# A change to a kernel

A Trainium2 kernel in raw Bass. Each change is traced through the code before it is run; then its result is given, and at the end why.

## The inputs

From the reference program:

~~~python
kernel_name = 'mk_early_fusion_d1_tok_img2048_r4_c209aa'
~~~

The reference program's inputs, by name, type and shape:

~~~text
x: float32 [8, 192, 64, 2]
txt: float32 [8, 128, 512]
L0_tok_log_dt: float32 [192]
L0_tok_B_ri: float32 [192, 64, 2]
L0_tok_inv_A_real: float32 [192, 64]
L0_tok_A_imag: float32 [192, 64]
L0_attn_Wq: float32 [512, 512]
L0_attn_Wk: float32 [512, 128]
L0_attn_Wv: float32 [512, 128]
L0_attn_Wo: float32 [512, 512]
L0_ffn_w1: float32 [2048, 512]
L0_ffn_b1: float32 [2048]
L0_ffn_w2: float32 [512, 2048]
L0_ffn_b2: float32 [512]
~~~

## The kernel

This version passes the check below. Parts that the changes do not touch are left out, as marked.

~~~python
from contextlib import ExitStack
import numpy as np
import concourse.bass as bass
from concourse import mybir
from concourse.alu_op_type import AluOpType as ALU
ACT = mybir.ActivationFunctionType
AX = mybir.AxisListType
F32 = mybir.dt.float32
BF16 = mybir.dt.bfloat16
P = 128
BATCH, TOK, TXT, D = 8, 192, 128, 512
SEQ = TOK + TXT
# ... lines 13 to 15 left out
INNER = 2048
KC = D // P
IC = INNER // P
LV = 8
ROWS = TOK // 2
ROUND = 12582912.0
# ... lines 22 to 57 left out
def state_space_tables(nc, env, x, log_dt, B_ri, inv_A, A_imag, masks_d, cols):
    colA, colA2, colB, colB2, colY1, colY2, C1, C2 = cols
    HN = 2 * NS
    with ExitStack() as ctx:
        sb = lambda n, s, d=F32: ctx.enter_context(nc.sbuf_tensor(n, s, d))
        sem = lambda n: ctx.enter_context(nc.semaphore(n))
# ... lines 64 to 141 left out
        def _(dve):
# ... lines 143 to 150 left out
            ts(whole[:, :], whole[:, :], -126.0, ROUND, ALU.max, ALU.add)
            ch.wait()
            ts(whole[:, :], whole[:, :], ROUND, None, ALU.subtract)
            ch.wait()
            stt(rest[:, :], whole[:, :], -LN2_A, logs[:, :], ALU.mult, ALU.add)
            ts(power[:, :], whole[:, :], 127.0, None, ALU.add)
            ch.wait()
            stt(rest[:, :], whole[:, :], -LN2_B, rest[:, :], ALU.mult, ALU.add)
# ... lines 159 to 161 left out
            for inv_factorial in (1 / 720.0, 1 / 120.0, 1 / 24.0, 1 / 6.0, 0.5, 1.0):
                ch.wait()
                stt(poly[:, :], poly[:, :], inv_factorial, rest[:, :], ALU.add, ALU.mult)
            ch.wait()
            stt(exps[:, :], poly[:, :], 1.0, power[:, :].bitcast(F32), ALU.add, ALU.mult)
# ... lines 167 to 180 left out
            ts(S(K1), S(W), INV2PI, ROUND, ALU.mult, ALU.add)
            ch.wait()
            ts(S(K1), S(K1), ROUND, None, ALU.subtract)
            ch.wait()
            stt(S(T0), S(K1), -PI_A, S(W), ALU.mult, ALU.add)
            ch.wait()
            stt(S(T0), S(K1), -PI_B, S(T0), ALU.mult, ALU.add)
            ch.wait()
            stt(S(T0), S(K1), -PI_C, S(T0), ALU.mult, ALU.add)
# ... lines 190 to 192 left out
            def wrap(o, a, t):
                ts(t, a, ROUND, ROUND, ALU.add, ALU.subtract)
                ch.wait()
                tt(o, a, t, ALU.subtract)
                ch.wait()
            wrap(level[:, 0, :], S(U), S(K1))
            ts(S(T1), S(U), 0.25, None, ALU.add)
            ch.wait()
            ts(S(K1), S(T1), ROUND, ROUND, ALU.add, ALU.subtract)
            ch.wait()
            ts(S(U), level[:, 0, :], 1.0, None, ALU.mult)
            nc.vector.tensor_tensor(S(T1), S(T1), S(K1), ALU.subtract).then_inc(s_turn, 1)
# ... lines 205 to 214 left out
            ts(cs[:, :, :, :], sn[:, :, :, :], 0.25, None, ALU.add)
            ts(tmp[:, :, :, :], sn[:, :, :, :], ROUND, ROUND, ALU.add, ALU.subtract)
            ch.wait()
            nc.vector.tensor_tensor(sn[:, :, :, :], sn[:, :, :, :], tmp[:, :, :, :], ALU.subtract).then_inc(s_turn, 1)
            dve.wait_ge(s_turn, 2)
            ts(tmp[:, :, :, :], cs[:, :, :, :], ROUND, ROUND, ALU.add, ALU.subtract)
            ch.wait()
            nc.vector.tensor_tensor(cs[:, :, :, :], cs[:, :, :, :], tmp[:, :, :, :], ALU.subtract).then_inc(s_turn, 1)
            dve.wait_ge(s_exp, 2)
            stt(S(EM), S(E1), 1.0, S(TH), ALU.add, ALU.mult)
# ... lines 225 to 232 left out
            tt(S(D2), S(D2), S(K1), ALU.add)
            ch.wait()
            stt(S(RE), S(SH), -2.0, S(EM), ALU.mult, ALU.add)
# ... lines 236 to 242 left out
            tt(S(T1), S(T1), S(T0), ALU.subtract)
            stt(S(GI), S(GI), -1.0, S(K1), ALU.mult, ALU.subtract)
# ... lines 245 to 255 left out
            tt(S(GR), S(T0), S(K1), ALU.subtract)
            tt(S(GI), S(BR), S(BI), ALU.add)
# ... lines 258 to 279 left out
            tt(YY[:, :, 0, :], kt(q0), kt(q1), ALU.subtract)
            tt(YY[:, :, 1, :], kt(q1), kt(q0), ALU.subtract)
            ts(q2, q2, -1.0, None, ALU.mult)
            ch.wait()
            tt(YY[:, :, 2:4, :], twice(q2), twice(sn[:, 0]), ALU.subtract)
# ... lines 285 to 308 left out
def state_space_rows(nc, env, cols, hrows):
# ... lines 310 to 312 left out
    with ExitStack() as ctx:
        sb = lambda n, s, d=F32: ctx.enter_context(nc.sbuf_tensor(n, s, d))
        sem = lambda n: ctx.enter_context(nc.semaphore(n))
# ... lines 316 to 332 left out
        def _(dve):
            for c in range(NCH):
# ... lines 335 to 342 left out
                nc.vector.tensor_tensor(va[:, s], va[:, s], vb[:, s], ALU.add).then_inc(s_sum, 1)
                dve.wait_ge(s_m1, 2 * c + 2)
                dve.wait_ge(s_m2, 2 * c + 2)
                nc.vector.tensor_tensor(wa[:, s], wa[:, s], wb[:, s], ALU.add).then_inc(s_sum, 1)
                for j, (full, hi, lo) in enumerate(((va, vh, vl), (wa, wh, wl))):
# ... lines 348 to 351 left out
                    nc.vector.tensor_tensor(lo[:, s], full[:, s].rearrange("p h a b -> p h (a b)"), hi[:, s], ALU.subtract).then_inc(s_lo, 1)
# ... lines 353 to 404 left out
    for slot in range(2):
        body(slot, 0, slot)
    with engine.Fori(1, count // 2) as i:
        for slot in range(2):
# ... lines 409 to 422 left out
def weights(nc, env, Wq, Wk, Wv, Wo, w1, b1, w2, b2, txt, hrows):
    with ExitStack() as ctx:
        sb = lambda n, s, d=F32: ctx.enter_context(nc.sbuf_tensor(n, s, d))
        sem = lambda n: ctx.enter_context(nc.semaphore(n))
# ... lines 427 to 506 left out
        def _(dve):
            for i, (w, src, hi, lo) in enumerate(SPL):
                dve.wait_ge(s_hi, i + 1)
                nc.vector.tensor_tensor(lo, src, hi, ALU.subtract).then_inc(s_lo, 1)
            for u in range(U):
                dve.wait_ge(s_row[u % RING], 16 * (u // RING + 1))
                nc.vector.tensor_reduce(sizes[:, u // 16, u % 16:u % 16 + 1], wrow[:, u % RING, :], AX.X, ALU.add,
# ... lines 514 to 520 left out
            nc.vector.tensor_reduce(total[:, :], sizes[:, :, :], AX.X, ALU.add).then_inc(s_total, 1)
# ... lines 522 to 535 left out
def project(nc, env, hrows, qscr, kscr):
    NT = 3
    with ExitStack() as ctx:
        sb = lambda n, s, d=F32: ctx.enter_context(nc.sbuf_tensor(n, s, d))
        sem = lambda n: ctx.enter_context(nc.semaphore(n))
# ... lines 541 to 561 left out
        def _(sp):
            sp.wait_ge(s_clear, 1)
            def load(n, i, slot):
                if not isinstance(n, int) or n >= 2:
                    sp.wait_ge(s_z, n - 1)
                sp.dma_start(X[:, slot, 0:2, :], hrows[n, 0:2 * P, :].rearrange("(t p) d -> p t d", p=P)).then_inc(s_x[slot], 16)
                sp.dma_start(X[0:64, slot, 2, :], hrows[n, 2 * P:SEQ, :]).then_inc(s_x[slot], 16)
# ... lines 569 to 581 left out
            load(0, 0, 0)
            load(1, 0, 1)
            store(0, 0, 0)
            load(2, 1, 0)
            store(1, 0, 1)
            load(3, 1, 1)
            with sp.Fori(1, BATCH // 2 - 1) as i:
                for slot in range(2):
                    store(2 * i + slot, i, slot)
                    load(2 * i + slot + 2, i + 1, slot)
# ... lines 592 to 596 left out
        def _(dve):
# ... lines 598 to 600 left out
            def body(n, i, slot):
# ... lines 602 to 610 left out
                nc.vector.tensor_scalar(ve[:, :], mv[:, :, 1], 1e-5, None, ALU.add).then_inc(s_ve, 1)
                dve.wait_ge(s_rs, n + 1)
                if not isinstance(n, int) or n >= 1:
                    dve.wait_ge(s_t, KC * n)
                for t in range(NT):
                    z = nc.vector.tensor_scalar(Z[:, t, :], X[:, slot, t, :], mv[:, t, 0:1], rstd[:, t:t + 1], ALU.subtract, ALU.mult)
                z.then_inc(s_z, 1)
                for k in range(KC):
                    dve.wait_ge(s_zh, KC * n + k + 1)
                    nc.vector.tensor_tensor(zl[:, slot, k, :], psT[k % 2][:, 0:SEQ], zh[:, slot, k, :], ALU.subtract).then_inc(s_zl, 1)
                for u in range(UN):
# ... lines 622 to 624 left out
                    if not (isinstance(n, int) and n == 0 and u < 2):
# ... lines 626 to 632 left out
        def _(pool):
            pool.wait_ge(s_zc, 1)
            def body(n, i, slot):
                pool.wait_ge(s_ve, n + 1)
                nc.gpsimd.tensor_tensor(rstd[:, :], ve[:, :], half[:, :], ALU.pow).then_inc(s_rs, 1)
                for u in range(UN):
# ... lines 639 to 641 left out
                    if not (isinstance(n, int) and n == 0 and u == 0):
                        pool.wait_ge(s_rl, UN * n + u)
                    nc.gpsimd.tensor_tensor(rot[0:r, 0, 0, :], m[0:r, b, 0, :], m[0:r, b, 1, :], ALU.subtract).then_inc(s_rot, 1)
                    nc.gpsimd.tensor_tensor(rot[0:r, 0, 1, :], m[0:r, b, 2, :], m[0:r, b, 3, :], ALU.add).then_inc(s_rot, 1)
                    pool.wait_ge(s_rh, UN * n + u + 1)
                    nc.gpsimd.tensor_tensor(parts[0:r, u % 2, 1], rot[0:r, 0], parts[0:r, u % 2, 0], ALU.subtract).then_inc(s_rl, 1)
            batch_pairs(pool, body)
        @block.scalar
        def _(act):
            def body(n, i, slot):
                for k in range(KC):
                    act.wait_ge(s_t, KC * n + k + 1)
                    if k == 0 and (not isinstance(n, int) or n >= 2):
# ... lines 655 to 657 left out
                for u in range(UN):
# ... lines 659 to 661 left out
                    if not isinstance(n, int) or n >= 1 or u == 2:
# ... lines 663 to 668 left out
        def _(pe):
            def body(n, i, slot):
                pe.wait_ge(s_z, n + 1)
                for k in range(KC):
                    if not (isinstance(n, int) and n == 0 and k < 2):
# ... lines 674 to 680 left out
                H, L = zh[:, slot], zl[:, slot]
                for u in range(UN):
                    r = P if u < 2 else 64
                    b = (3 * slot + u) % 2
                    if not (isinstance(n, int) and n == 0 and u < 2):
                        pe.wait_ge(s_m, 4 * (UN * n + u) - 4)
                    for eo in range(2):
                        w = (lambda t, k: t[:, k, u, eo, :]) if u < 2 else (lambda t, k: t[:, k, 0, eo, :])
                        wh, wl = (env["wqh"], env["wql"]) if u < 2 else (env["wkh"], env["wkl"])
                        for k in range(KC):
                            o = psE[2 * b + eo][0:r, 0:SEQ]
                            nc.tensor.matmul(o, w(wh, k), H[:, k, :], start=(k == 0), stop=False)
                            nc.tensor.matmul(o, w(wh, k), L[:, k, :], start=False, stop=False)
                            last = nc.tensor.matmul(o, w(wl, k), H[:, k, :], start=False, stop=(k == KC - 1))
                    last.then_inc(s_qk, 1)
                if not isinstance(n, int) or n >= 1:
                    pe.wait_ge(s_vout, n)
                for t, (r, p0) in enumerate(((P, 0), (P, 0), (64, 0), (64, 64))):
# ... lines 699 to 701 left out
                    for k in range(KC):
                        nc.tensor.matmul(o, H[:, k, tok], env["wvh"][:, k, :], start=(k == 0), stop=False)
                        nc.tensor.matmul(o, H[:, k, tok], env["wvl"][:, k, :], start=False, stop=False)
# ... lines 705 to 707 left out
def attention(nc, env, hrows, qscr, kscr, mscr, h1):
    NT = 3
    BODY, TAIL = 5 * KV, 1 + 6 + KC + NT
    with ExitStack() as ctx:
        sb = lambda n, s, d=F32: ctx.enter_context(nc.sbuf_tensor(n, s, d))
        sem = lambda n: ctx.enter_context(nc.semaphore(n))
# ... lines 714 to 746 left out
        def first(n, k=1):
            return isinstance(n, int) and n < k
# ... lines 749 to 756 left out
        last = lambda n: isinstance(n, int) and n == BATCH - 1
# ... lines 758 to 761 left out
        def _(sp):
            sp.wait_ge(s_zero, 7)
            def load(n, i, slot):
                q, km, ke = qs[slot], kmax[slot], kexp[slot]
                if not first(n, 2):
                    sp.wait_ge(s_free, uses(n - 1, 0))
                    sp.wait_ge(s_hst[slot], 32 * i)
                qv = qscr[n].rearrange("h r e p t -> (r e p) h t")
                kv = kscr[n].rearrange("h r e p t -> (r e p) h t")
                for dst, src in ((q[0:32], qv), (q[32:48], qv[0:16]), (km[0:16], kv[0:16]), (km[16:48], kv),
                                 (ke[0:16], kv[0:16]), (ke[16:48], kv)):
                    sp.dma_start(dst, src).then_inc(s_in[slot], 16)
                sp.dma_start(X[:, slot, 0:2, :], hrows[n, 0:2 * P, :].rearrange("(t p) d -> p t d", p=P)).then_inc(s_in[slot], 16)
                sp.dma_start(X[0:64, slot, 2, :], hrows[n, 2 * P:SEQ, :]).then_inc(s_in[slot], 16)
            def rows(n, i, slot):
                sp.wait_ge(s_free, uses(n - 1, BODY + 1 + (START if first(n) else 0)))
# ... lines 778 to 786 left out
            load(0, 0, 0)
            load(1, 0, 1)
            rows(0, 0, 0)
            for slot in range(2):
                rows(slot + 1, (slot + 1) // 2, 1 - slot)
                store(slot, 0, slot)
                load(slot + 2, 1, slot)
            with sp.Fori(1, BATCH // 2 - 1) as i:
                for slot in range(2):
                    rows(2 * i + slot + 1, i + slot, 1 - slot)
                    store(2 * i + slot, i, slot)
                    load(2 * i + slot + 2, i + 1, slot)
# ... lines 799 to 821 left out
        def _(pe):
            def bank(n, j):
                if not (isinstance(n, int) and uses(n, j) < 2):
# ... lines 825 to 852 left out
            def scores(n, g, slot):
                q, k = qs[slot], kexp[slot]
                for pair in range(2):
                    u = 2 * (KV * n + g) + pair
                    if not (first(n) and g == 0):
# ... lines 858 to 866 left out
            def scores2(n, half, slot):
                q, k = qs[slot], kexp[slot]
                if not (first(n) and half == 0):
# ... lines 870 to 877 left out
            def values(n, g, n_slot):
                if not (first(n) and g == 0):
# ... lines 880 to 941 left out
        def _(act):
            def exps(n, g):
                for pair in range(2):
                    act.wait_ge(s_kk, 2 * (KV * n + g) + pair + 1)
                    if pair == 0 and not (first(n) and g < 2):
                        act.wait_ge(s_pv, KV * n + g - 1)
                    nc.scalar.activation(prob[:, g % 2, 2 * pair:2 * pair + 2, :], psS[pair][:, :, :], ACT.Exp, scale=DK ** -0.5).then_inc(s_exp, 1)
            def out(n, g):
                act.wait_ge(s_pv, KV * n + g + 1)
                if g == 0 and not first(n):
                    act.wait_ge(s_use, uses(n - 1, BODY + 7))
                nc.scalar.copy(O[:, g, 0:SEQ], psO[:, 0:SEQ]).then_inc(s_o, 1)
            def body(n, i, slot):
                for g in range(KV):
                    if g % 4 == 0:
                        act.wait_ge(s_k2, 2 * n + g // 4 + 1)
                        if not first(n):
# ... lines 959 to 970 left out
        def _(dve):
# ... lines 972 to 988 left out
            def split_maxima(n, b):
# ... lines 990 to 994 left out
                nc.vector.tensor_tensor(mh[:, :, 1, :], mx[:, :, :], mh[:, :, 0, :], ALU.subtract)
                nc.vector.tensor_tensor(mh2[:, 1, :], mx2[:, :], mh2[:, 0, :], ALU.subtract).then_inc(s_mt, 1)
                split.end()
                o = bank(n, b)[:, :].bitcast(BF16)
                if not (isinstance(n, int) and n < 0):
# ... lines 1000 to 1002 left out
            def place_values(n, slot):
                if not first(n, 2):
# ... lines 1005 to 1009 left out
            def body(n, i, slot):
                if not last(n):
                    for g in range(KV):
                        maxima(n, 5 * g, g)
                    split_maxima(n, BODY)
                    place_values(n + 1, 1 - slot)
                j = tail_at(n)
                norm.begin(n)
                for half in range(2):
                    for t in range(NT):
                        r = P if t < 2 else 64
                        o = bank(n, j)[0:r, :].rearrange("p (h c) -> p h c", c=2 * DK)
                        j += 1
                        norm.link(nc.vector.reciprocal(rinv[0:r, half, t, :], o[:, :, DK]))
                        norm.wait()
                        nc.vector.tensor_tensor(att[0:r, t, 256 * half:256 * half + 256].rearrange("p (h d) -> p h d", d=DK),
                                                o[:, :, 0:DK], spread(rinv[0:r, half, t, :], 2, DK), ALU.mult).then_inc(s_free, 1)
                norm.end()
                for k in range(KC):
                    o = bank(n, j)
                    j += 1
                    dve.wait_ge(s_ah, KC * n + k + 1)
                    nc.vector.tensor_tensor(al[:, k, :], o[:, 0:SEQ], ah[:, k, :], ALU.subtract).then_inc(s_free, 1)
                for t in range(NT):
                    r = P if t < 2 else 64
                    o = bank(n, j)
                    j += 1
                    nc.vector.tensor_tensor(X[0:r, slot, t, :], o[0:r, :], X[0:r, slot, t, :], ALU.add).then_inc(s_free, 1)
            for g in range(KV):
                maxima(-1, START + 5 * g, g)
            split_maxima(-1, START + BODY)
            dve.wait_ge(s_clear, 7)
            place_values(0, 0)
            over_batches(dve, body)
def feed_forward(nc, env, h1, out):
    TILES = BATCH * SEQ // P
    Q4 = INNER // 512
    with ExitStack() as ctx:
        sb = lambda n, s, d=F32: ctx.enter_context(nc.sbuf_tensor(n, s, d))
        sem = lambda n: ctx.enter_context(nc.semaphore(n))
        H = sb("H", [P, 2, D])
        z, hb = sb("z3", [P, D]), sb("hb", [P, 2, D])
        gate = sb("gate3", [P, 1])
        stats, mv = sb("stats3", [P, 6]), sb("mv3", [P, 2])
        sc1, sc2 = sb("sc1", [P, 16]), sb("sc2", [P, 2, 16])
        sg1, sg2 = sb("sg1", [P, 2]), sb("sg2", [P, 2])
        az, ag, ss = sb("az", [P, 1]), sb("ag", [P, 2]), sb("ss", [P, 2])
        xq, gq = sb("xq", [P, 2, KC, P], BF16), sb("gq", [P, 2, IC, P], BF16)
        g = sb("g", [P, 2, INNER])
        junk = sb("junk", [P, INNER], BF16)
        y = sb("y", [P, 2, D])
        NUMBERS = (-0.5, -1.0, 1e-5, 1e-6, 1.0 / INNER, D ** -0.5, INNER ** -0.5)
        expo = sb("expo", [P, len(NUMBERS)])
        ROOT, INVERT, EPS_LN, EPS_RMS, PER_INNER, BY_D, BY_INNER = (expo[:, j:j + 1] for j in range(len(NUMBERS)))
        psX = ctx.enter_context(nc.psum_tensor("psX", [P, KC, P], F32))
        psH = [ctx.enter_context(nc.psum_tensor(f"psH{i}", [P, 512], F32)) for i in range(4)]
        psG = [ctx.enter_context(nc.psum_tensor(f"psG{i}", [P, KC, P], F32)) for i in range(2)]
        psY = ctx.enter_context(nc.psum_tensor("psY", [P, 512], F32))
        ident = env["ident"]
        s_h = [sem(f"s_h_in{i}") for i in range(2)]
        s_yst = [sem(f"s_y_stored{i}") for i in range(2)]
        s_c = sem("s_ffn_consts")
        s_d, s_p, s_p1, s_p2 = (sem(n) for n in ("s_ffn_dve_steps", "s_ffn_norm_steps", "s_ffn_scale1_steps", "s_ffn_scale2_steps"))
        (s_ve, s_rstd, s_az, s_sc1, s_q1, s_xt, s_xq, s_f1, s_pre, s_gelu, s_sq, s_ag, s_sc2, s_q2, s_gt, s_gq, s_f2, s_y, s_hb) = (
            sem(n) for n in ("s_ve3", "s_rstd3", "s_az", "s_scale1", "s_q1", "s_xt", "s_xq", "s_f1", "s_pre", "s_gelu", "s_sq", "s_ag",
                             "s_scale2", "s_q2", "s_gt", "s_gq", "s_f2", "s_y", "s_hb"))
        rows_in, rows_out = (t.rearrange("b s d -> (b s) d").rearrange("(n p) d -> n p d", p=P) for t in (h1, out))
        block = ctx.enter_context(nc.Block())
        first = lambda n, k=1: isinstance(n, int) and n < k
        def over_rounds(engine, body):
            def peeled(n):
                body(n, n // 2, n % 2, tuple(0 <= n + d < TILES for d in (2, 1, 0, -1)))
            for n in range(-2, 3):
                peeled(n)
            with engine.Fori(1, TILES // 2 - 2) as i:
                body(2 * i + 1, i, 1, (True,) * 4)
                body(2 * i + 2, i + 1, 0, (True,) * 4)
            for n in range(TILES - 3, TILES + 1):
                peeled(n)
        @block.sync
        def _(sp):
            def load(n, i, slot):
                if not first(n, 2):
# ... lines 1093 to 1103 stand in the diff
        @block.vector
        def _(dve):
            ch = Steps(dve, s_d)
            for j, value in enumerate(NUMBERS):
                c = nc.vector.memset(expo[:, j:j + 1], value)
            c.then_inc(s_c, 1)
            def statistics(n, i, slot):
                ch.begin(n)
                dve.wait_ge(s_h[slot], 16 * i + 16)
                ch.link(nc.vector.bn_stats(stats[:, :], H[:, slot, :]))
                ch.wait()
                if not first(n):
                    dve.wait_ge(s_sc1, n)
                nc.vector.memset(gate[:, :], 0.0)
                nc.vector.bn_aggr(mv[:, :], stats[:, :]).then_inc(s_ve, 1)
            def normalise(n, i, slot):
                dve.wait_ge(s_rstd, n + 1)
                dve.wait_ge(s_ve, n + 1)
                if not first(n):
                    dve.wait_ge(s_xt, n)
                ch.link(nc.vector.tensor_scalar(z[:, :], H[:, slot, :], mv[:, 0:1], sc1[:, 1:2], ALU.subtract, ALU.mult))
                ch.wait()
                nc.vector.tensor_reduce(az[:, :], z[:, :], AX.X, ALU.max, apply_absolute_value=True).then_inc(s_az, 1)
                ch.end()
            def body(n, i, slot, tiles):
                normal, quant, now, behind = tiles
                if now:
                    for q in range(Q4):
                        dve.wait_ge(s_f1, Q4 * n + q + 1)
                        if q == 0 and not first(n, 2):
                            dve.wait_ge(s_gt, Q4 * (n - 1))
                        c = slice(q * 512, (q + 1) * 512)
                        nc.vector.scalar_tensor_tensor(out=g[:, slot, c], in0=psH[q][:, :], scalar=sg1[:, slot:slot + 1], in1=env["b1bc"][:, c],
                                                       op0=ALU.mult, op1=ALU.add).then_inc(s_pre, 1)
                if quant:
# ... lines 1139 to 1154 stand in the diff
                    dve.wait_ge(s_hb, n)
                    if not (isinstance(n, int) and n < 3):
                        dve.wait_ge(s_yst[1 - slot], 16 * (i - 1 + slot))
                    nc.vector.scalar_tensor_tensor(out=y[:, 1 - slot, :], in0=psY[:, :], scalar=sg2[:, 1 - slot:2 - slot], in1=hb[:, 1 - slot, :],
                                                   op0=ALU.mult, op1=ALU.add).then_inc(s_y, 1)
                if now:
                    dve.wait_ge(s_sc2, n + 1)
                    dve.wait_ge(s_sq, n + 1)
                    nc.vector.tensor_scalar(g[:, slot, :], g[:, slot, :], sc2[:, slot, 8:9], ROUND, ALU.mult, ALU.add).then_inc(s_q2, 1)
            over_rounds(dve, body)
        @block.gpsimd
        def _(pool):
            pool.wait_ge(s_c, 1)
            ch, ch1, ch2 = Steps(pool, s_p), Steps(pool, s_p1), Steps(pool, s_p2)
            wm = env["wmean"]
            def link(c, ins):
                c.link(ins)
                c.wait()
            def scales(c, t, size, done, unit, wmean):
                tt = nc.gpsimd.tensor_tensor
                link(c, tt(t[:, 5:6], size, t[:, 4:5], ALU.mult))
                tt(t[:, 12:13], ROOT, ROOT, ALU.mult)
                link(c, nc.gpsimd.tensor_scalar(t[:, 6:7], t[:, 5:6], 1e-5, 1.0 / 127.0, ALU.max, ALU.mult))
                link(c, tt(t[:, 7:8], t[:, 6:7], INVERT, ALU.pow))
                tt(unit, t[:, 6:7], wm[:, wmean:wmean + 1], ALU.mult)
                tt(t[:, 8:9], t[:, 4:5], t[:, 7:8], ALU.mult).then_inc(done, 1)
            def body(n, i, slot, tiles):
                normal, quant, now, behind = tiles
                tt = nc.gpsimd.tensor_tensor
                if quant:
                    m = n + 1
                    ch1.begin(m)
                    pool.wait_ge(s_az, m + 1)
                    if not first(m):
                        pool.wait_ge(s_q1, m)
                    if not first(m, 2):
# ... lines 1191 to 1201 stand in the diff
                    pool.wait_ge(s_ve, m + 1)
                    link(ch, tt(sc1[:, 0:1], mv[:, 1:2], EPS_LN, ALU.add))
                    tt(sc1[:, 1:2], sc1[:, 0:1], ROOT, ALU.pow).then_inc(s_rstd, 1)
                if now:
                    t = sc2[:, slot]
                    ch2.begin(n)
                    pool.wait_ge(s_sq, n + 1)
                    link(ch2, tt(t[:, 0:1], ss[:, slot:slot + 1], PER_INNER, ALU.mult))
                    link(ch2, tt(t[:, 2:3], t[:, 0:1], EPS_RMS, ALU.add))
                    link(ch2, tt(t[:, 3:4], t[:, 2:3], ROOT, ALU.pow))
                    link(ch2, tt(t[:, 4:5], t[:, 3:4], BY_INNER, ALU.mult))
                    pool.wait_ge(s_ag, n + 1)
                    scales(ch2, t, ag[:, slot:slot + 1], s_sc2, sg2[:, slot:slot + 1], 1)
                    ch2.end()
                if normal:
                    pool.wait_ge(s_rstd, m + 1)
                    link(ch, tt(sc1[:, 9:10], sc1[:, 1:2], sc1[:, 1:2], ALU.mult))
                    link(ch, tt(sc1[:, 10:11], sc1[:, 9:10], mv[:, 1:2], ALU.mult))
                    link(ch, tt(sc1[:, 2:3], sc1[:, 10:11], EPS_RMS, ALU.add))
# ... lines 1221 to 1226 stand in the diff
            def body(n, i, slot, tiles):
                normal, quant, now, behind = tiles
                def gelu(q):
                    if now:
                        act.wait_ge(s_pre, Q4 * n + q + 1)
                        c = slice(q * 512, (q + 1) * 512)
                        nc.scalar.activation(g[:, slot, c], g[:, slot, c], ACT.Gelu).then_inc(s_gelu, 1)
                def turned(q):
                    if behind:
                        act.wait_ge(s_gt, Q4 * (n - 1) + q + 1)
                        if q == 0 and not (isinstance(n, int) and n < 3):
                            act.wait_ge(s_f2, n - 2)
# ... lines 1239 to 1244 stand in the diff
                        act.wait_ge(s_sc2, n - 1)
                    nc.scalar.activation(junk[:, :], g[:, slot, :], ACT.Square, accum_out=ss[:, slot:slot + 1]).then_inc(s_sq, 1)
            over_rounds(act, body)
        @block.tensor
        def _(pe):
            def body(n, i, slot, tiles):
                normal, quant, now, behind = tiles
                if now:
                    pe.wait_ge(s_xq, n + 1)
                    for q in range(Q4):
                        if not first(n):
                            pe.wait_ge(s_pre, Q4 * (n - 1) + q + 1)
                        for k in range(KC):
                            mm = nc.tensor.matmul(psH[q][:, :], xq[:, slot, k, :], env["w1T"][:, k, q * 512:(q + 1) * 512],
                                                  start=(k == 0), stop=(k == KC - 1))
                        mm.then_inc(s_f1, 1)
                if behind:
                    pe.wait_ge(s_q2, n)
                    for q in range(Q4):
                        if not (isinstance(n, int) and n == 1 and q < 2):
                            pe.wait_ge(s_gq, Q4 * (n - 1) + q - 1)
                        for c in range(4):
                            mm = nc.tensor.transpose(psG[q % 2][:, c, :], g[:, 1 - slot, (4 * q + c) * P:(4 * q + c + 1) * P], ident[:, :])
                        mm.then_inc(s_gt, 1)
                if quant:
                    pe.wait_ge(s_q1, n + 2)
                    if not (isinstance(n, int) and n < 0):
                        pe.wait_ge(s_xq, n + 1)
                    for k in range(KC):
                        mm = nc.tensor.transpose(psX[:, k, :], z[:, k * P:(k + 1) * P], ident[:, :])
                    mm.then_inc(s_xt, 1)
                if behind:
                    if not (isinstance(n, int) and n == 1):
                        pe.wait_ge(s_y, n - 1)
                    for c in range(IC):
                        if c % 4 == 0:
                            pe.wait_ge(s_gq, Q4 * (n - 1) + c // 4 + 1)
                        mm = nc.tensor.matmul(psY[:, :], gq[:, 1 - slot, c, :], env["w2T"][:, c, :], start=(c == 0), stop=(c == IC - 1))
                    mm.then_inc(s_f2, 1)
            over_rounds(pe, body)
def build(nc, x, txt, log_dt, B_ri, inv_A, A_imag, Wq, Wk, Wv, Wo, w1, b1, w2, b2, rope, masks, out):
    hrows = nc.dram_tensor("hrows", (BATCH, SEQ, D), F32).ap()
    qscr = nc.dram_tensor("qscr", (BATCH, HEADS, 2, 2, DK // 2, SEQ), BF16).ap()
    kscr = nc.dram_tensor("kscr", (BATCH, KV, 2, 2, DK // 2, SEQ), BF16).ap()
    mscr = nc.dram_tensor("mscr", (BATCH, 2, HEADS, SEQ), BF16).ap()
    h1 = nc.dram_tensor("h1", (BATCH, SEQ, D), F32).ap()
    with ExitStack() as ctx:
        sb = lambda n, s, d=F32: ctx.enter_context(nc.sbuf_tensor(n, s, d))
        env = {"ident": sb("ident", [P, P]), "identb": sb("identb", [P, P], BF16)}
        env["masks"], maskb = sb("masks", [P, 3 * P]), sb("maskb", [P, 3 * P], BF16)
        env["maskb"] = maskb
        env["hide"], env["hide2"], env["hideT"], env["hideT2"] = maskb[:, 0:P], maskb[:, P:P + 64], maskb[:, P + 64:2 * P + 64], maskb[:, 2 * P + 64:3 * P]
        with ExitStack() as c2:
            cols = [c2.enter_context(nc.sbuf_tensor(n, [P, LV, TOK], F32)) for n in
                    ("colA", "colA2", "colB", "colB2", "colY1", "colY2", "C1", "C2")]
            state_space_tables(nc, env, x, log_dt, B_ri, inv_A, A_imag, masks, cols)
            state_space_rows(nc, env, cols, hrows)
        for i, n in enumerate(("wqh", "wql")):
            env[n] = sb(n, [P, KC, 2, 2, P], BF16)
        for n in ("wkh", "wkl"):
            env[n] = sb(n, [P, KC, 1, 2, 64], BF16)
        for n in ("wvh", "wvl"):
            env[n] = sb(n, [P, KC, KV * DK], BF16)
        for n in ("woh", "wol"):
            env[n] = sb(n, [P, KC, D], BF16)
        env["w1T"], env["w2T"] = sb("w1T", [P, KC, INNER], BF16), sb("w2T", [P, IC, D], BF16)
        env["b1bc"], env["b2bc"] = sb("b1bc", [P, INNER]), sb("b2bc", [P, D])
        env["wmean"] = sb("wmean", [P, 2])
        env["rope"] = sb("rope", [P, 2, SEQ])
        env["loads"] = [(env["rope"][:, :, :], rope), (env["b1bc"][:, :], b1.partition_broadcast(P)), (env["b2bc"][:, :], b2.partition_broadcast(P))]
        weights(nc, env, Wq, Wk, Wv, Wo, w1, b1, w2, b2, txt, hrows)
        with ExitStack() as c2:
            env["V"] = c2.enter_context(nc.sbuf_tensor("V", [P, BATCH, 3, KV, DK], F32))
            project(nc, env, hrows, qscr, kscr)
            attention(nc, env, hrows, qscr, kscr, mscr, h1)
        feed_forward(nc, env, h1, out)
_INS = ["x", "txt", "L0_tok_log_dt", "L0_tok_B_ri", "L0_tok_inv_A_real", "L0_tok_A_imag",
        "L0_attn_Wq", "L0_attn_Wk", "L0_attn_Wv", "L0_attn_Wo",
        "L0_ffn_w1", "L0_ffn_b1", "L0_ffn_w2", "L0_ffn_b2"]
def kernel(**inputs):
# ... lines 1325 to 1341 left out
~~~

## The check

Each version is built for the chip and then run in the instruction-level simulator with its race detector on. The run must end, and the outputs must be finite and agree with the reference within bounds. A version can fail by a data race, a semaphore race, a deadlock, NaN or inf, wrong values, a read of memory that it has not written, or a refusal by the build. The simulator fills memory that was never written with NaN and refuses most reads of bytes that still belong to an earlier tile.

## Change 1, to the kernel above

~~~diff
--- before.py
+++ after.py
@@ -1093,11 +1093,12 @@
                     sp.wait_ge(s_hb, n - 1)
                 sp.dma_start(H[:, slot, :], rows_in[n]).then_inc(s_h[slot], 16)
             def body(n, i, slot, tiles):
-                if tiles[0]:
-                    load(n + 2, i + 1, slot)
                 if tiles[3]:
                     sp.wait_ge(s_y, n)
                     sp.dma_start(rows_out[n - 1], y[:, 1 - slot, :]).then_inc(s_yst[1 - slot], 16)
+                if tiles[0] and not (isinstance(n, int) and n == TILES - 3):
+                    load(n + 3, i + 1 + slot, 1 - slot)
+            load(0, 0, 0)
             over_rounds(sp, body)
             for slot in range(2):
                 sp.wait_ge(s_yst[slot], 16 * TILES // 2)
@@ -1139,16 +1140,12 @@
                     dve.wait_ge(s_sc1, n + 2)
                     dve.wait_ge(s_az, n + 2)
                     nc.vector.tensor_scalar(z[:, :], z[:, :], sc1[:, 8:9], ROUND, ALU.mult, ALU.add).then_inc(s_q1, 1)
+                if normal:
+                    statistics(n + 2, i + 1, slot)
                 if now:
                     dve.wait_ge(s_gelu, Q4 * n + Q4)
                     nc.vector.tensor_reduce(ag[:, slot:slot + 1], g[:, slot, :], AX.X, ALU.max, apply_absolute_value=True).then_inc(s_ag, 1)
-                if quant:
-                    dve.wait_ge(s_xt, n + 2)
-                    if not (isinstance(n, int) and n < 1):
-                        dve.wait_ge(s_f1, Q4 * n)
-                    nc.vector.tensor_scalar(xq[:, 1 - slot], psX[:, :, :], ROUND, None, ALU.subtract).then_inc(s_xq, 1)
                 if normal:
-                    statistics(n + 2, i + 1, slot)
                     normalise(n + 2, i + 1, slot)
                 if behind:
                     dve.wait_ge(s_f2, n)
@@ -1191,11 +1188,6 @@
                         pool.wait_ge(s_pre, Q4 * (m - 1))
                     scales(ch1, sc1, az[:, :], s_sc1, sg1[:, 1 - slot:2 - slot], 0)
                     ch1.end()
-                if now:
-                    pool.wait_ge(s_h[slot], 16 * i + 16)
-                    if not first(n, 2):
-                        pool.wait_ge(s_y, n - 1)
-                    tt(hb[:, slot, :], H[:, slot, :], env["b2bc"][:, :], ALU.add).then_inc(s_hb, 1)
                 if normal:
                     m = n + 2
                     ch.begin(m)
@@ -1221,6 +1213,11 @@
                     link(ch, tt(sc1[:, 3:4], sc1[:, 2:3], ROOT, ALU.pow))
                     link(ch, tt(sc1[:, 4:5], sc1[:, 3:4], BY_D, ALU.mult))
                     ch.end()
+                if quant:
+                    pool.wait_ge(s_h[1 - slot], 16 * (i + slot) + 16)
+                    if not first(n, 1):
+                        pool.wait_ge(s_y, n)
+                    tt(hb[:, 1 - slot, :], H[:, 1 - slot, :], env["b2bc"][:, :], ALU.add).then_inc(s_hb, 1)
             over_rounds(pool, body)
         @block.scalar
         def _(act):
@@ -1239,6 +1236,11 @@
                         nc.scalar.activation(gq[:, 1 - slot, 4 * q:4 * q + 4], psG[q % 2][:, :, :], ACT.Copy, bias=-ROUND).then_inc(s_gq, 1)
                 for step, q in ((gelu, 0), (gelu, 1), (turned, 0), (gelu, 2), (turned, 1), (gelu, 3), (turned, 2), (turned, 3)):
                     step(q)
+                if quant:
+                    act.wait_ge(s_xt, n + 2)
+                    if not (isinstance(n, int) and n < 1):
+                        act.wait_ge(s_f1, Q4 * n)
+                    nc.scalar.activation(xq[:, 1 - slot], psX[:, :, :], ACT.Copy, bias=-ROUND).then_inc(s_xq, 1)
                 if now:
                     act.wait_ge(s_gelu, Q4 * n + Q4)
                     if not first(n, 2):
~~~

### Trace

1. The hunks, in order.
 - Sync: the load at the start of a round (tile n+2, slot) becomes a load of tile n+3 into slot 1-slot after the store, skipped at n = TILES-3, with load(0,0,0) ahead. Touches H, s_h, s_hb.
 - Vector: statistics(n+2) moves ahead of the ag reduction; the xq write leaves Vector. Touches stats, mv, gate, s_ve, s_xq.
 - Pool: the hb add for tile n (slot) becomes one for tile n+1 (1-slot), at the end of the round. Touches hb, H, s_hb, s_y.
 - Scalar: the xq write arrives as an ACT Copy with bias -ROUND, between the gelu/turned steps and Square. Touches psX, xq, s_xt, s_f1, s_xq.

2. Round flags. TILES = 8*320/128 = 20. Flags are normal 0<=n+2<20, quant 0<=n+1<20, now 0<=n<20, behind 0<=n-1<20. Peeled rounds run n=-2..2; Fori i=1..7 (the end is TILES//2-2 = 8, exclusive if rounds 17..20 follow) gives n=3..16; then 17..20. Normal holds for -2..17, quant -1..18, now 0..19, behind 1..20.

3. Load indices. load(0) comes first, then round -2 (slot 0, i=-1) loads tile 1 with index i+1+slot=0 into slot 1. Round -1 (n//2=-1, slot 1) loads tile 2, index 1, slot 0. Round 0 loads tile 3, index 1, slot 1. Round 3 (i=1, slot 1) loads tile 6, index 3, slot 0. Round 16 (i=8, slot 0) loads tile 19, index 9, slot 1. Round 17 is TILES-3 and is skipped; later rounds have tiles[0] false. All 20 tiles load once.

4. What guards the reload? The printed part of load shows `sp.wait_ge(s_hb, n - 1)` with n the tile, directly under `if not first(n, 2):`; hunk 1 begins at 1093 with that wait. Tile n overwrites tile n-2, so s_hb >= n-1 means hb of tile n-2 is done. Does that also cover Vector's readers of H, bn_stats and the z subtraction of tile n-2? Pool's hb add of tile m=n+1 now runs in round n after the normal block of tile n+2, which waits for s_ve >= n+3. Vector raises that after statistics(n+2), which follows normalise(n+1) of the preceding round in Vector order. Completion of normalise(n+1)'s read of H is held by ch.wait before the Vector goes on. In rounds where normal is true Pool's hb therefore follows normalise(n+1). Also ch1 of tile n+1 waits s_az >= n+2, and az reads z after ch.wait, so the H read of tile n+1 is complete. Since Pool waits s_az and then finishes hb after, the chain to Sync exists. This holds in round 18 too, where quant is true and normal false, though no load remains.

5. hb arithmetic. Round -1: slot 1, i=-1, target slot 0, wait s_h[0] >= 16*(−1+1)+16=16, tile 0. Round 0: slot 1, wait 16, tile 1. Round 3: tile 4, slot 0, wait 16*(1+1)+16=48, the third load of slot 0. Exact. s_h[0] could only be above 48 if tile 6 had loaded, which needs s_hb >= 5, that is, this add. Is a later load of the same slot able to share the count? No, for the same reason: each load waits for the previous tile's hb, hence its landing.

6. hb buffer reuse. Tile n+1 goes to slot 1-slot, last holding tile n-1; its reader is y of tile n-1 in round n (behind), the n-th s_y increment. The wait is s_y >= n for n >= 1, skipped at n=-1 and n=0. At n=0 tile 1 is a first use of slot 1. At n=1, hb tile 2 waits s_y >= 1, y of tile 0. Correct. Vector's wait for y in round n is s_hb >= n: tile n-1's hb done, made in round n-2. But s_hb may now be n+1 or not; a >= wait on a single Pool producer is in order.

7. Deadlock search, round n. Pool hb(n+1) waits s_y n, which Vector raises at the end of round n's behind block after s_f2 >= n. s_f2 needs psY matmuls after s_gq, from Scalar. Vector in round n: g add needs s_f1 (PE, s_xq n+1); quant needs s_sc1 n+2 (Pool ch1 of round n); statistics(n+2) needs s_h of tile n+2, loaded by Sync in round n-1 after the store that waits s_y n-1. That load waits s_hb >= n+1, hb of tile n, done by Pool in round n-1 after s_y >= n-1, raised by Vector in round n-1. It closes without a cycle. Statistics also waits s_sc1 >= n+2, Pool ch1 in round n, which needs s_az n+2 (earlier round), s_q1 n+1 and a pre count from round n. Fine.
 Then ag waits s_gelu; normalise waits s_rstd n+3, made by Pool in its normal block, and s_xt n+2. Where does Pool stand? After ch1 in round n it goes to s_ve n+3, rstd, then now: s_sq n+1. PE's s_xt n+2 needs s_q1 n+2 and s_xq n+1 after its `behind` transposes, which need s_gq from Scalar, in order with turned. turned waits s_gt; PE waits s_q2 >= n from round n-1. Scalar's xq(n+1) waits s_xt n+2, and PE raises it after the fourth s_gt, before psY. Scalar's s_f1 >= 4n refers to tile n-1's matmuls. No circle.

8. Does Scalar's xq delay something circular? Square follows it; Pool's s_sq chain and Vector's final q2 follow Square; Vector's normalise waits s_xt and s_rstd, not s_sq; rstd precedes s_sq in Pool. PE's next tile waits s_xq n+2. Its psX overwrite waits s_xq n+1, as before. Round -1: quant with m=0; gelu and turned do nothing, xq waits s_xt >= 1. Opens.

9. mv hazard: statistics(n+2) now issues bn_aggr earlier. Who still reads mv of tile n+1? Vector's normalise(n+1) precedes, completed. Pool reads mv in `tt(sc1[:, 10:11], sc1[:, 9:10], mv[:, 1:2], ...)` in round n-1, linked, before ch1 of round n. Statistics waits s_sc1 >= n+2 via `dve.wait_ge(s_sc1, n)` with n the tile n+2, which Pool raises after those. Closed. sc1[:,1:2] read by normalise(n+1) before Pool writes rstd: Pool waits s_ve n+3, after. sc1[:,8:9] read by q1 is covered by `pool.wait_ge(s_q1, m)`. az is rewritten in normalise(n+2) after s_rstd n+3, which follows Pool's ch1 reads. gate and stats are Vector's own; bn_stats(n+2) over stats follows bn_aggr(n+1), observed through s_ve in normalise(n+1).

10. z: normalise(n+2) overwrites z read by PE transposes of tile n+1, with q1's z before. `dve.wait_ge(s_xt, n)` with tile n+2 gives s_xt >= n+2, tile n+1's transpose. Before, the xq write carried the same wait; it remains here. At round 18 normal is false, so no normalise overwrites z.

11. Step counter: `ch` on Vector begins in statistics and ends in normalise. The ag reduction now falls between without link, so it does not touch s_d. ch.begin(n) with explicit tile numbers is unchanged in count: one link for bn_stats, one for z.

12. xq buffer on Scalar: slot 1-slot for tile n+1, last read by tile n-1's matmuls; s_f1 >= 4n covers them. PSUM banks: psX is [P,4,128] fp32, one 2 KiB bank. PE writes it after s_xq n+1; Scalar reads after s_xt. No other engine reads it. Output bf16 in SBUF, Copy with immediate bias, as for gq. Values: z was rounded by adding ROUND, fp32 1.0*x - ROUND is exact, integers up to 127 in bf16.

13. Other users of Vector's removed waits. g slot write: `dve.wait_ge(s_gt, Q4*(n-1))`; the earlier Square reader of g, of tile n-2, is covered by Vector's s_sq wait in round n-2. The removed s_xt wait in the last quant round 18 guarded only xq. ag at slot: its reader, Pool scales of tile n-2, is ordered through s_sc2 of the previous round. Pool's `pool.wait_ge(s_pre, Q4 * (m - 1))` protects sg1 and is untouched. Does the race detector see ss ordering by Scalar? `act.wait_ge(s_sc2, n - 1)` stays.

14. Pool hb versus H readers: both read, no conflict. y store order: y slot 1-slot waits s_yst; in Sync the store precedes the new load, final waits are 16*10=160. Does a DMA queue wait delay the store? Load in round n waits s_hb n+2, Pool hb(n+1) of the same round, which waits s_y n, already observed by the store. Sync's next store needs s_y n+1. In round 2, load of tile 5 waits s_hb 4, tile 3's hb, made by Pool in round 2 last. Consistent; at round -1 load of tile 2 waits s_hb 1, made in Pool round -1. Round -2 load of tile 1 has no wait.

15. The riskiest new access is the early reload of H in round n over tile n+1's rows; Pool's s_az wait before its s_hb increment closes it. The peeled ends, counts and cross-engine waits meet exactly, and no engine operand is illegal. The forecast is a pass, with residual risk in the left-out Steps helper.

Verdict before the run: it passes the check (chance of passing: 85 in 100).

### Result

The version passed the check.

## Why change 1 passed

A near version deadlocked:

~~~text
DeadlockException: Deadlock detected!
simulate(): machine quiescent with 62 timeline(s) still parked — deadlock:
  core 0 I-10052: parked on SemWait { wait: SyncWait { sync_type: semaphore, id: 192, ant_name: Some("s_ve3"), wait_mode: sem_ge_imm, wait_value: Some(1), wait_reg: None }, receive_overhead_ns: 35 }
  core 0 I-10546: parked on SemWait { wait: SyncWait { sync_type: semaphore, id: 197, ant_name: Some("s_xt"), wait_mode: sem_ge_imm, wait_value: Some(1), wait_reg: None }, receive_overhead_ns: 8 }
[cut]
~~~

From that version to this one:

~~~diff
--- before.py
+++ after.py
@@ -1094,9 +1094,10 @@
                 sp.dma_start(H[:, slot, :], rows_in[n]).then_inc(s_h[slot], 16)
             def body(n, i, slot, tiles):
-                if tiles[0] and not (isinstance(n, int) and n == TILES - 3):
-                    load(n + 3, i + 1 + slot, 1 - slot)
                 if tiles[3]:
                     sp.wait_ge(s_y, n)
                     sp.dma_start(rows_out[n - 1], y[:, 1 - slot, :]).then_inc(s_yst[1 - slot], 16)
+                if tiles[0] and not (isinstance(n, int) and n == TILES - 3):
+                    load(n + 3, i + 1 + slot, 1 - slot)
+            load(0, 0, 0)
             over_rounds(sp, body)
             for slot in range(2):
~~~

The easiest place to break is the start of the new load schedule. Each round now loads tile `n + 3`, so rounds -2, -1 and 0 fetch tiles 1, 2 and 3. Tile 0 is fetched only by `load(0, 0, 0)` ahead of `over_rounds(sp, body)`.

The near version lacked that line. `statistics(0, 0, 0)` waits for `s_h[0]` at 16. Tile 1 raises only `s_h[1]`, and the load of tile 2 waits for `s_hb` at 1, which needs tile 0's `hb` and so `s_h[0]` at 16. The message shows waits for the first `s_ve3` and the first `s_xt`; both are likely downstream of this missing load. The two differing versions also swap load and store. The swap alone forms no cycle in the code, since the load in round n needs `s_y` at n and Vector's `y` write needs only an older store. That variant was not run.

Later reloads hold because `load` waits `s_hb` at its tile number minus 1. Pool raises that count only after `pool.wait_ge(s_az, m + 1)` for the same tile, and `az` follows Vector's last read of `H`. The moved `xq` write keeps its `s_xt` and `s_f1` waits on Scalar. The deciding rule is from the code: a semaphore wait needs an increment that can be reached.

On a chip. No chip run of this version is shown, and a pass in the simulator leaves that open.

The trace in hindsight. The forecast was right. Step 3 decided it: it ran the load indices from `load(0, 0, 0)` through round 17 and found all 20 tiles loaded once. Steps 4 and 5 closed the reload of `H`.

Step 7 has one false phrase: "a pre count from round n". With m = n + 1, `pool.wait_ge(s_pre, Q4 * (m - 1))` asks for 4n, which Vector reaches in round n-1. The absence of a cycle stands.

Step 11 rested on the left-out `Steps` helper, and step 15 names that doubt; the pass settles it for this simulated run.

To carry over. When a prefetch loop is shifted one tile further ahead, list the tiles loaded in the first rounds and find which line loads tile 0, then check that each reload waits for a signal behind the last reader of that slot.
